# A change to a kernel

A Trainium2 kernel in raw Bass. Each change is traced through the code before it is run; then its result is given, and at the end why.

## The kernel

This version passes the check below. Parts that the changes do not touch are left out, as marked.

~~~python
from contextlib import ExitStack
import concourse.bass as bass
from concourse import mybir
ALU = mybir.AluOpType
ACT = mybir.ActivationFunctionType
F32 = mybir.dt.float32
F16 = mybir.dt.float16
I32 = mybir.dt.int32
U32 = mybir.dt.uint32
AX_X = mybir.AxisListType.X
P = 128
T = 512
NT = T // P
PAD = 2
BLK = 32
TAPS = 3
LN_EPS = 1e-5
W_EPS = 1e-10
W_UP = 64.0
SEL_UP = 1024.0
SCALE = float(T) ** -0.5
X_BLK, XEXT_BLK, CONV_BLK, CEXT_BLK = range(4)
SOFTPOS_STEPS = 5
LN1_STEPS = 11
LN2_STEPS = 5
SCORE_BANK = (0, 1, 2, 3)
FFN_BANK = (4, 5, 0, 1)
QUERY_BANK = (2, 3, 4, 5)
ATTEND_BANK = (0, 1, 2, 3)
VALUE_BANK = (4, 5, 0, 1)
POOL_CHUNKS = (0, 1)
DVE_CHUNKS = (2, 3)
def lm_tower(nc, ids, emb, pos, conv_w, conv_b, spos0, spos1, w_qkv, b_qkv, w_out_t, b_out, w_ffn_t, b_ffn, out):
    B = out.shape[0]
    ctx = ExitStack()
    with ctx:
        def sb(name, shape, dt=F32):
            return ctx.enter_context(nc.sbuf_tensor(name, shape, dt))
        def sem(name):
            return ctx.enter_context(nc.semaphore(name))
# ... lines 41 to 48 left out
        conv_w_lo = sb("conv_w_lo", [P, TAPS, P], F16)
        spos_hi = sb("spos_hi", [P, 2, P], F16)
        spos_lo = sb("spos_lo", [P, 2, P], F16)
        w_qkv_sb = sb("w_qkv_sb", [P, 3 * NT, T])
        b_qkv_sb = sb("b_qkv_sb", [P, 3 * NT])
        w_out_sb = sb("w_out_sb", [P, NT, T])
        w_ffn_sb = sb("w_ffn_sb", [P, NT, T])
        b_out_sb = sb("b_out_sb", [P, T])
        b_ffn_sb = sb("b_ffn_sb", [P, T])
        b_wide = sb("b_wide", [P, 2, NT, P])
# ... lines 59 to 71 left out
        xe = sb("xe", [P, NT, P])
        ch_max = sb("ch_max", [P, 2, NT])
        ch_sum = sb("ch_sum", [P, 2, NT])
        ch_rcp = sb("ch_rcp", [P, 2, NT])
        shifted = sb("shifted", [P, NT, P])
        ch_exp = sb("ch_exp", [P, NT, P])
        sel = sb("sel", [P, NT, P])
        x_hi = sb("x_hi", [P, PAD + T], F16)
        x_lo = sb("x_lo", [P, PAD + T], F16)
        sel_hi = sb("sel_hi", [P, T], F16)
        sel_lo = sb("sel_lo", [P, T], F16)
# ... lines 83 to 90 left out
        nt_hi = sb("nt_hi", [P, NT, T], F16)
        nt_lo = sb("nt_lo", [P, NT, T], F16)
# ... lines 93 to 111 left out
        n2t_lo = sb("n2t_lo", [P, NT, T], F16)
        y = sb("y", [P, NT, T])
        below = y
        n_blocks = w_qkv_sb[:, 0:NT, :]
        n_t = w_qkv_sb[:, NT:2 * NT, :]
        p_blocks = w_qkv_sb[:, 2 * NT:, :]
        p_t = prob
        n2_blocks = w_out_sb[:, :, :]
        n2_t = n2
        h1_ffn_last, y_last = h_attn, n
        ln_eps = sb("ln_eps", [P, 1])
        spare = sb("spare", [P, 1])
        mm = [ctx.enter_context(nc.psum_tensor(f"mm{k}", [P, T], F32)) for k in range(6)]
        tp = mm[4:6]
        fr = [ctx.enter_context(nc.psum_tensor(f"fr{k}", [P, T], F32)) for k in range(2)]
# ... lines 127 to 147 left out
        idx_ready = sem("idx_ready")
        rows_gathered = sem("rows_gathered")
        xe_ready = sem("xe_ready")
        x_t_ready = sem("x_t_ready")
        h_x_ready = sem("h_x_ready")
        softpos_step = sem("softpos_step")
        ch_exp_ready = sem("ch_exp_ready")
        sel_t_ready = sem("sel_t_ready")
        sel_high = sem("sel_high")
        sel_split = sem("sel_split")
        x_split = sem("x_split")
# ... lines 159 to 162 left out
        h_ext_ready = sem("h_ext_ready")
# ... lines 164 to 166 left out
        n_ready = sem("n_ready")
        n_turned = sem("n_turned")
        n_moved = sem("n_moved")
        row_term_ready = sem("row_term_ready")
        h_attn_ready = sem("h_attn_ready")
        nt_ready, nt_high, nt_split = sem("nt_ready"), sem("nt_high"), sem("nt_split")
# ... lines 173 to 195 left out
        def half(j):
            return slice(j * P, (j + 1) * P)
        def chunk(moved, c):
            return moved.rearrange("p i (c j b) -> p c j i b", c=NT, j=NT)[:, c, :, :, :]
        def rows(tile):
            return tile.rearrange("p (j i b) -> p j i b", j=NT, i=NT)
        block = ctx.enter_context(nc.Block())
        @block.sync
        def _(sp):
            sp.sem_inc(y_stored, 64)
            sp.dma_start(ids_sb[:, :], ids).then_inc(ids_loaded, 16)
            def load_qk(c):
                for part in range(2):
                    sp.dma_start(w_qkv_sb[:, part * NT + c, :], w_qkv[part * T + c * P:part * T + (c + 1) * P, :]
                                 ).then_inc(qk_loaded[c], 16)
            load_qk(0)
            sp.dma_start(pos_sb[:, :, :], pos).then_inc(pos_loaded, 16)
            sp.dma_start(conv_w_sb[:, :, :], conv_w).then_inc(tower_loaded, 16)
            sp.dma_start(conv_b_sb[:, :], conv_b).then_inc(tower_loaded, 16)
            sp.dma_start(spos_sb[:, 0, :], spos0).then_inc(tower_loaded, 16)
            sp.dma_start(spos_sb[:, 1, :], spos1).then_inc(tower_loaded, 16)
            sp.dma_start(b_qkv_sb[:, :], b_qkv).then_inc(tower_loaded, 16)
            for c in range(1, NT):
                load_qk(c)
            sp.wait_ge(rows_gathered, 64)
            sp.dma_start(w_qkv_sb[:, 2 * NT:, :],
                         w_qkv[2 * T:, :].rearrange("(c p) t -> p c t", p=P)).then_inc(out_loaded, 16)
            sp.dma_start(w_out_sb[:, :, :], w_out_t.rearrange("(c p) t -> p c t", p=P)).then_inc(out_loaded, 16)
            sp.dma_start(b_out_sb[:, :], b_out.partition_broadcast(P)).then_inc(out_loaded, 16)
            sp.dma_start(w_ffn_sb[:, :, :], w_ffn_t.rearrange("(c p) t -> p c t", p=P)).then_inc(ffn_loaded, 16)
            sp.dma_start(b_ffn_sb[:, :], b_ffn.partition_broadcast(P)).then_inc(ffn_loaded, 16)
            def move_blocks(dst, src, turned, b, moved):
                sp.wait_ge(turned, 4 * b + 4)
                for i in range(NT):
                    for m in range(NT):
                        sp.dma_start(dst[m * BLK:(m + 1) * BLK, i, :], src[i * BLK:(i + 1) * BLK, m, :]
                                     ).then_inc(moved, 16)
            def store_rows(b):
                for j in range(NT):
                    sp.wait_ge(y_ready, 4 * b + (j + 5))
                    sp.dma_start(out[b, half(j), :], y[:, j, :]).then_inc(y_stored, 16)
            def batch(b, prev, tower):
                move_blocks(p_t, p_blocks, p_turned, b, p_moved)
                if prev:
                    store_rows(b - 1)
                if tower:
                    move_blocks(n_t, n_blocks, n_turned, b, n_moved)
                move_blocks(n2_t, n2_blocks, n2_turned, b, n2_moved)
            batch(0, False, True)
            with sp.Fori(1, B - 2) as b:
                batch(b, True, True)
            batch(B - 2, True, False)
            store_rows(B - 2)
            for j in range(NT):
                sp.wait_ge(y_ready, 4 * (B - 1) + (j + 5))
                sp.dma_start(out[B - 1, half(j), :], y_last[:, j, :]).then_inc(y_stored, 16)
            sp.wait_ge(y_stored, 64 * (B + 1))
        @block.gpsimd
        def _(pool):
            nc.gpsimd.memset(ident[:, :], 0.0).then_inc(ident_zeroed, 1)
            nc.gpsimd.memset(x_hi[:, 0:PAD], 0.0).then_inc(pads_zeroed, 1)
            nc.gpsimd.memset(x_lo[:, 0:PAD], 0.0).then_inc(pads_zeroed, 1)
            nc.gpsimd.memset(ones[:, :], 1.0).then_inc(consts_ready, 1)
            nc.gpsimd.memset(ln_eps[:, :], LN_EPS).then_inc(consts_ready, 1)
            pool.wait_ge(ident_zeroed, 1)
            nc.gpsimd.affine_select(out=ident[:, :], in_=ident[:, :], compare_op=ALU.not_equal, fill=1.0,
                                    base=0, pattern=[[-1, P]], channel_multiplier=1).then_inc(consts_ready, 1)
            pool.wait_ge(ids_loaded, 16)
            def take_ids(b):
                nc.gpsimd.tensor_copy(idx[:, :], ids_sb[:, bass.ts(b, NT)]).then_inc(idx_ready, 1)
            def gather():
                for c in range(NT):
                    nc.gpsimd.indirect_dma_start(
                        out=gathered_sb[:, c, :], out_offset=None, in_=emb,
                        in_offset=bass.IndirectOffsetOnAxis(ap=idx[:, c:c + 1], axis=0)
                    ).then_inc(rows_gathered, 16)
            def add_attention_bias(j):
                nc.gpsimd.tensor_tensor(out=h_attn[:, j, :], in0=h[:, j, :], in1=attn_bias[:, :],
                                        op=ALU.add).then_inc(h_attn_ready, 1)
            def add_ffn_bias(b):
                pool.wait_ge(y_ready, 4 * b + 4)
                for j in range(NT):
                    pool.wait_ge(h1_ready, 4 * b + (j + 1))
                    nc.gpsimd.tensor_tensor(out=h1_ffn[:, j, :], in0=h1[:, j, :], in1=b_ffn_sb[:, :],
                                            op=ALU.add).then_inc(h1_ffn_ready, 1)
# ... lines 281 to 290 left out
            take_ids(2)
            pool.wait_ge(idx_ready, 3)
            gather()
            pool.wait_ge(bias_ready, 4)
            pool.wait_ge(ffn_loaded, 32)
            pool.wait_ge(n_ready, 4)
            for j in range(NT):
                add_attention_bias(j)
            def low(dst, src, hi, high_done, at, done):
                pool.wait_ge(high_done, at)
                nc.gpsimd.tensor_tensor(out=rows(dst), in0=src, in1=rows(hi), op=ALU.subtract).then_inc(done, 1)
            def batch(b, prev, gather_next):
                pool.wait_ge(n_ready, 4 * b + 8)
                for j in range(NT - 1):
                    pool.wait_ge(h1_begun, 4 * b + (j + 1))
                    add_attention_bias(j)
                if gather_next:
                    pool.wait_ge(xe_ready, b + 3)
                    take_ids(b + 3)
                    pool.wait_ge(idx_ready, b + 4)
                pool.wait_ge(h1_begun, 4 * b + 4)
                add_attention_bias(NT - 1)
                if prev:
                    for c in POOL_CHUNKS:
                        low(n2t_lo[:, c, :], chunk(n2_t, c), n2t_hi[:, c, :], n2t_high, 4 * b + (c - 3), n2t_split)
                    for c in POOL_CHUNKS:
                        low(nt_lo[:, c, :], chunk(n_t, c), nt_hi[:, c, :], nt_high, 4 * b + (c + 5), nt_split)
                if gather_next:
                    gather()
                for c in POOL_CHUNKS:
                    low(pt_lo[:, c, :], chunk(p_t, c), pt_hi[:, c, :], pt_high, 4 * b + (c + 1), pt_split)
                add_ffn_bias(b)
            batch(0, False, True)
            with pool.Fori(1, B - 3) as b:
                batch(b, True, True)
            batch(B - 3, True, False)
            batch(B - 2, True, False)
            for c in POOL_CHUNKS:
                low(n2t_lo[:, c, :], chunk(n2_t, c), n2t_hi[:, c, :], n2t_high, 4 * (B - 2) + (c + 1), n2t_split)
            for j in range(NT):
                pool.wait_ge(h1_ready, 4 * (B - 1) + (j + 1))
                nc.gpsimd.tensor_tensor(out=h1_ffn_last[:, j, :], in0=h1[:, j, :], in1=b_ffn_sb[:, :],
                                        op=ALU.add).then_inc(h1_ffn_ready, 1)
        @block.tensor
        def _(pe):
            def transpose4(dst, src, done):
                for c in range(NT):
                    last = nc.tensor.transpose(dst[:, half(c)], src(c), ident[:, :])
                last.then_inc(done, 1)
# ... lines 340 to 345 left out
            def x_transpose(f):
                pe.wait_ge(xe_ready, f + 1)
                transpose4(fr[0], lambda c: xe[:, c, :], x_t_ready)
            def sel_transpose(f, w):
                pe.wait_ge(softpos_step, SOFTPOS_STEPS * (2 * f + (w + 1)))
                transpose4(fr[1], lambda c: sel[:, c, :], sel_t_ready)
            def convolution(f):
                pe.wait_ge(x_split, f + 1)
                for k in range(TAPS):
                    nc.tensor.matmul(fr[0][:, :], conv_w_hi[:, k, :], x_hi[:, k:k + T], start=(k == 0), stop=False)
                    nc.tensor.matmul(fr[0][:, :], conv_w_hi[:, k, :], x_lo[:, k:k + T], start=False, stop=False)
                    last = nc.tensor.matmul(fr[0][:, :], conv_w_lo[:, k, :], x_hi[:, k:k + T],
                                            start=False, stop=(k == TAPS - 1))
                last.then_inc(conv_ready, 1)
            def conv_transpose(f):
                pe.wait_ge(h_conv_ready, f + 1)
                transpose4(fr[1], lambda c: h[:, CONV_BLK, half(c)], conv_t_ready)
            def extension(f, w):
                pe.wait_ge(sel_split, 2 * f + (w + 1))
                if w == 0:
                    pe.wait_ge(h_conv_ready, f + 1)
# ... lines 367 to 372 left out
            def nt_transpose(f, j, bank):
                pe.wait_ge(n_ready, 4 * f + 4)
                transpose4(bank, lambda c: n[:, c, half(j)], nt_ready)
# ... lines 376 to 379 left out
            def values(b, j):
                split_product(mm[VALUE_BANK[j]], lambda c: nt_hi[:, c, half(j)], lambda c: nt_lo[:, c, half(j)],
                              lambda c: vo_hi[:, c, :], lambda c: vo_lo[:, c, :], v_ready)
            def scores(b, j):
                if j < 2:
                    pe.wait_ge(v_split, 4 * b + (j + 3))
                if j == 0:
                    pe.wait_ge(q_split, 4 * b + 4)
                split_product(mm[SCORE_BANK[j]], lambda c: q_hi[:, c, half(j)], lambda c: q_lo[:, c, half(j)],
                              lambda c: nt_hi[:, c, :], lambda c: nt_lo[:, c, :], scores_ready)
# ... lines 390 to 491 left out
            def batch(b, prev, tower):
                f, g = b + 1, b + 2
                scores(b, 0)
                if tower:
                    pe.wait_ge(h_ext_ready, 2 * g)
                    x_transpose(g)
                scores(b, 1)
                if tower:
                    sel_transpose(g, 0)
                scores(b, 2)
                scores(b, 3)
                if not prev:
                    pe.wait_ge(x_split, g + 1)
                    pe.wait_ge(sel_split, 2 * g + 1)
                    for j in range(NT):
                        nt_transpose(f, j, (fr + tp)[j])
                    pe.wait_ge(nt_split, 4 * f + 2)
                if tower:
                    convolution(g)
                if prev:
                    ffn(b - 1, 0, 4 * b)
# ... lines 513 to 592 left out
        def _(act):
            def high(dst, src, ready, ready_at, done, bias=None):
                act.wait_ge(ready, ready_at)
                if bias is None:
                    nc.scalar.activation(dst, src, ACT.Copy).then_inc(done, 1)
                else:
                    nc.scalar.activation(dst, src, ACT.Identity, bias=bias).then_inc(done, 1)
            def channel_exp(f, w):
                act.wait_ge(softpos_step, SOFTPOS_STEPS * (2 * f + w) + 2)
                nc.scalar.activation(ch_exp[:, :, :], shifted[:, :, :], ACT.Exp).then_inc(ch_exp_ready, 1)
            def store_x(f):
                act.wait_ge(x_t_ready, f + 1)
                nc.scalar.activation(x_hi[:, PAD:], fr[0][:, :], ACT.Copy)
                if not (isinstance(f, int) and f == 0):
                    act.wait_ge(h_attn_ready, 4 * f - 3)
                nc.scalar.activation(h[:, X_BLK, :], fr[0][:, :], ACT.Copy).then_inc(h_x_ready, 1)
            def sel_half(f, w):
                act.wait_ge(sel_t_ready, 2 * f + (w + 1))
                nc.scalar.activation(sel_hi[:, :], fr[1][:, :], ACT.Copy, scale=SEL_UP).then_inc(sel_high, 1)
            def store_conv(f):
                act.wait_ge(conv_ready, f + 1)
                if not (isinstance(f, int) and f == 0):
                    act.wait_ge(h_attn_ready, 4 * f)
                nc.scalar.activation(h[:, CONV_BLK, :], fr[0][:, :], ACT.Identity, bias=conv_b_sb[:, :],
                                     scale=1.0 / W_UP).then_inc(h_conv_ready, 1)
            def store_ext(f, w):
                act.wait_ge(ext_ready, 2 * f + (w + 1))
                blk = XEXT_BLK if w == 0 else CEXT_BLK
                nc.scalar.activation(h[:, blk, :], fr[0][:, :], ACT.Copy, scale=1.0 / (W_UP * SEL_UP)
                                     ).then_inc(h_ext_ready, 1)
            def rsqrt_guess(out_ln, out_rs, var, ready, ready_at, done, done_at):
                act.wait_ge(ready, ready_at)
                nc.scalar.activation(out_ln, var, ACT.Ln, bias=ln_eps[:, :]).then_inc(done, 1)
                act.wait_ge(done, done_at)
                nc.scalar.activation(out_rs, out_ln, ACT.Exp, scale=-0.5).then_inc(done, 1)
            def ln1_guess(f):
                rsqrt_guess(rstd1[:, 0, :], rstd1[:, 1, :], mv1[:, :, 1], ln1_step, LN1_STEPS * f + 8,
                            ln1_root, 2 * f + 1)
            def ln2_guess(b, j):
                rsqrt_guess(rstd2[:, 0, j:j + 1], rstd2[:, 1, j:j + 1], mv2[:, j, 1:2],
                            ln2_step, LN2_STEPS * (4 * b + j) + 2, ln2_root, 2 * (4 * b + j) + 1)
            def nt_half(f, j, bank):
                high(nt_hi[:, j, :], bank[:, :], nt_ready, 4 * f + (j + 1), nt_high)
            def ln1_normalise(f, blocks):
                act.wait_ge(n_scale_ready, f + 1)
                for j in blocks:
                    nc.scalar.activation(n[:, j, :], h[:, j, :], ACT.Identity, bias=rstd1[:, 4, j:j + 1],
                                         scale=rstd1[:, 3, j:j + 1]).then_inc(n_ready, 1)
            def ln2_normalise(b, j):
                act.wait_ge(n2_scale_ready, 4 * b + (j + 1))
                nc.scalar.activation(n2[:, j, :], h1[:, j, :], ACT.Identity, bias=rstd2[:, 4, j:j + 1],
                                     scale=rstd2[:, 3, j:j + 1]).then_inc(n2_ready, 1)
            def nt_half_moved(b, c):
                high(rows(nt_hi[:, c, :]), chunk(n_t, c), n_moved, 256 * b, nt_high)
            def pt_half_moved(b, c):
                high(rows(pt_hi[:, c, :]), chunk(p_t, c), p_moved, 256 * b + 256, pt_high)
            def n2t_half_moved(b, c):
                high(rows(n2t_hi[:, c, :]), chunk(n2_t, c), n2_moved, 256 * b + 256, n2t_high)
            def query_half(b, j):
                high(q_hi[:, j, :], mm[QUERY_BANK[j]][:, :], q_ready, 4 * b + (j + 1), q_high,
                     bias=q_bias[:, j:j + 1])
            def value_half(b, j):
                high(v_hi[:, j, :], mm[VALUE_BANK[j]][:, :], v_ready, 4 * b + (j + 1), v_high)
            def score_exp(b, j):
                act.wait_ge(shift_step, 3 * (4 * b + j) + 3)
                nc.scalar.activation(prob[:, j, :], mm[SCORE_BANK[j]][:, :], ACT.Exp, bias=s_bias[:, j:j + 1],
                                     scale=SCALE, accum_out=p_sum[:, j:j + 1]).then_inc(prob_ready, 1)
            def prob_half(b, j):
                high(pt_hi[:, :, half(j)], fr[j % 2][:, :].rearrange("p (c k) -> p c k", c=NT),
                     pt_ready, j + 1, pt_high)
# ... lines 663 to 672 left out
            def merged_half(dst, j, at):
                high(dst[:, j, :], mm[j][:, :], merged_ready, at + j + 1, merged_hi)
# ... lines 675 to 714 left out
            def begin_h1(b):
                act.wait_ge(h_attn_ready, 4 * b + 4)
                for j in range(NT):
                    nc.scalar.activation(h1[:, j, :], h_attn[:, j, :], ACT.Copy).then_inc(h1_begun, 1)
            def batch(b, prev, tower, embed_next):
                f, g = b + 1, b + 2
                if prev:
                    act.wait_ge(h1_ffn_ready, 4 * b)
                    act.wait_ge(n2_ready, 4 * b)
                begin_h1(b)
                if tower:
                    store_x(g)
                score_exp(b, 0)
                if tower:
                    sel_half(g, 0)
                score_exp(b, 1)
                if prev:
                    for c in range(NT):
                        n2t_half_moved(b - 1, c)
                score_exp(b, 2)
                score_exp(b, 3)
                if tower and prev:
                    store_conv(g)
                for c in range(NT):
                    if prev:
                        nt_half_moved(b, c)
                    else:
                        nt_half(f, c, (fr + tp)[c])
                if tower and not prev:
                    store_conv(g)
                if tower:
                    store_ext(g, 0)
                    channel_exp(g, 1)
                query_half(f, 0)
                if tower:
                    sel_half(g, 1)
                query_half(f, 1)
                if tower:
                    store_ext(g, 1)
                for c in range(NT):
                    pt_half_moved(b, c)
                if tower:
                    ln1_guess(g)
                query_half(f, 2)
                if tower:
                    ln1_normalise(g, (0,))
                query_half(f, 3)
                if tower:
                    ln1_normalise(g, (1, 2, 3))
                ln2_guess(b, 0)
                ln2_normalise(b, 0)
                ln2_guess(b, 1)
                ln2_normalise(b, 1)
                ln2_guess(b, 2)
                ln2_normalise(b, 2)
                ln2_guess(b, 3)
                value_half(f, 0)
                ln2_normalise(b, 3)
                value_half(f, 1)
                value_half(f, 2)
                value_half(f, 3)
                if embed_next:
                    channel_exp(g + 1, 0)
            batch(0, False, True, True)
            with act.Fori(1, B - 3) as b:
                batch(b, True, True, True)
            batch(B - 3, True, True, False)
            batch(B - 2, True, False, False)
            last, before = B - 1, B - 2
            act.wait_ge(h1_ffn_ready, 4 * last)
            act.wait_ge(n2_ready, 4 * last)
            begin_h1(last)
            score_exp(last, 0)
# ... lines 788 to 796 left out
            ln2_guess(last, 0)
            act.wait_ge(n2t_split, 4 * last)
            ln2_normalise(last, 0)
            ln2_guess(last, 1)
# ... lines 801 to 809 left out
        def _(dve):
            def low(dst, src, hi, high_done, at, done, bias=None):
                dve.wait_ge(high_done, at)
                if bias is None:
                    nc.vector.tensor_tensor(out=dst, in0=src, in1=hi, op=ALU.subtract).then_inc(done, 1)
                else:
                    nc.vector.scalar_tensor_tensor(out=dst, in0=src, scalar=bias, in1=hi, op0=ALU.add,
                                                   op1=ALU.subtract).then_inc(done, 1)
            def embed(f):
                dve.wait_ge(rows_gathered, 64 * (f + 1))
                if isinstance(f, int) and f == 0:
                    dve.wait_ge(pos_loaded, 16)
                nc.vector.scalar_tensor_tensor(out=xe[:, :, :], in0=gathered_sb[:, :, :], scalar=float(P) ** 0.5,
                                               in1=pos_sb[:, :, :], op0=ALU.mult, op1=ALU.add).then_inc(xe_ready, 1)
            def channel_shift(f, w):
                at = SOFTPOS_STEPS * (2 * f + w)
                if w == 0:
                    dve.wait_ge(xe_ready, f + 1)
                    src = xe[:, :, :]
                else:
                    dve.wait_ge(conv_t_ready, f + 1)
                    src = fr[1][:, :].rearrange("p (c k) -> p c k", c=NT)
                nc.vector.reduce_max(ch_max[:, w, :], src, AX_X).then_inc(softpos_step, 1)
                dve.wait_ge(softpos_step, at + 1)
                nc.vector.tensor_tensor(out=shifted[:, :, :], in0=src,
                                        in1=ch_max[:, w, :].unsqueeze(2).to_broadcast([P, NT, P]),
                                        op=ALU.subtract).then_inc(softpos_step, 1)
            def channel_softmax(f, w):
                at = SOFTPOS_STEPS * (2 * f + w)
                dve.wait_ge(ch_exp_ready, 2 * f + (w + 1))
                nc.vector.reduce_sum(ch_sum[:, w, :], ch_exp[:, :, :], AX_X).then_inc(softpos_step, 1)
                dve.wait_ge(softpos_step, at + 3)
                nc.vector.reciprocal(ch_rcp[:, w, :], ch_sum[:, w, :]).then_inc(softpos_step, 1)
                dve.wait_ge(softpos_step, at + 4)
                nc.vector.tensor_tensor(out=sel[:, :, :], in0=ch_exp[:, :, :],
                                        in1=ch_rcp[:, w, :].unsqueeze(2).to_broadcast([P, NT, P]),
                                        op=ALU.mult).then_inc(softpos_step, 1)
            def x_rest(f):
                low(x_lo[:, PAD:], fr[0][:, :], x_hi[:, PAD:], h_x_ready, f + 1, x_split)
            def sel_rest(f, w):
                dve.wait_ge(sel_high, 2 * f + (w + 1))
                nc.vector.scalar_tensor_tensor(out=sel_lo[:, :], in0=fr[1][:, :], scalar=SEL_UP, in1=sel_hi[:, :],
                                               op0=ALU.mult, op1=ALU.subtract).then_inc(sel_split, 1)
            def ln1_stats(blk):
                nc.vector.bn_stats(stats1[:, blk, :], h[:, blk, :]).then_inc(ln1_step, 1)
            def ln1_finish_stats(f):
                dve.wait_ge(ln1_step, LN1_STEPS * f + 4)
                nc.vector.memset(spare[:, :], 0.0)
                for j in range(NT):
                    nc.vector.bn_aggr(mv1[:, j, :], stats1[:, j, :]).then_inc(ln1_step, 1)
            def refine(r, var, root, root_at, step, at):
                dve.wait_ge(root, root_at)
                nc.vector.scalar_tensor_tensor(out=r[2], in0=var, scalar=LN_EPS, in1=r[1], op0=ALU.add,
                                               op1=ALU.mult).then_inc(step, 1)
                dve.wait_ge(step, at + 1)
                nc.vector.scalar_tensor_tensor(out=r[2], in0=r[2], scalar=-0.5, in1=r[1], op0=ALU.mult,
                                               op1=ALU.mult).then_inc(step, 1)
                dve.wait_ge(step, at + 2)
                return nc.vector.scalar_tensor_tensor(out=r[3], in0=r[2], scalar=1.5, in1=r[1], op0=ALU.add,
                                                      op1=ALU.mult)
# ... lines 870 to 878 left out
            def query_row_terms(b, tiles):
                for j in tiles:
                    if j == 0:
                        dve.wait_ge(n_ready, 4 * b + 4)
                    else:
                        dve.wait_ge(row_term_ready, 4 * b + j)
# ... lines 885 to 887 left out
            def nt_rest(f, j, bank):
                low(nt_lo[:, j, :], bank[:, :], nt_hi[:, j, :], nt_high, 4 * f + (j + 1), nt_split)
            def turn_blocks(dst, src, j, ready, ready_at, turned):
                dve.wait_ge(ready, ready_at)
                nc.vector.transpose(dst.rearrange("p m (c j b) -> p j c m b", c=NT, j=NT)[:, j, :, :, :].bitcast(U32),
                                    src[:, j, :].rearrange("p (c m a) -> p c m a", c=NT, m=NT).bitcast(U32)
                                    ).then_inc(turned, 1)
            def turn_n(b, j):
                turn_blocks(n_blocks, n, j, n_ready, 4 * b + (j + 1), n_turned)
            def turn_p(b, j):
                turn_blocks(p_blocks, prob, j, prob_ready, 4 * b + (j + 1), p_turned)
            def turn_n2(b, j):
                turn_blocks(n2_blocks, n2, j, n2_ready, 4 * b + (j + 1), n2_turned)
            def nt_rest_moved(b, c):
                low(rows(nt_lo[:, c, :]), chunk(n_t, c), rows(nt_hi[:, c, :]), nt_high, 4 * b + (c + 5), nt_split)
            def pt_rest_moved(b, c):
                low(rows(pt_lo[:, c, :]), chunk(p_t, c), rows(pt_hi[:, c, :]), pt_high, 4 * b + (c + 1), pt_split)
            def n2t_rest_moved(b, c):
                low(rows(n2t_lo[:, c, :]), chunk(n2_t, c), rows(n2t_hi[:, c, :]), n2t_high, 4 * b + (c + 1), n2t_split)
            def query_rest(b, j):
                low(q_lo[:, j, :], mm[QUERY_BANK[j]][:, :], q_hi[:, j, :], q_high, 4 * b + (j + 1), q_split,
                    bias=q_bias[:, j:j + 1])
            def value_rest(b, j):
                low(v_lo[:, j, :], mm[VALUE_BANK[j]][:, :], v_hi[:, j, :], v_high, 4 * b + (j + 1), v_split)
            def score_shift(b, j):
                at = 3 * (4 * b + j)
                dve.wait_ge(scores_ready, 4 * b + (j + 1))
                if j == 0:
                    dve.wait_ge(row_term_ready, 4 * b + 4)
                nc.vector.reduce_max(s_max[:, j:j + 1], mm[SCORE_BANK[j]][:, :], AX_X).then_inc(shift_step, 1)
                dve.wait_ge(shift_step, at + 1)
                nc.vector.tensor_tensor(out=s_top[:, j:j + 1], in0=s_max[:, j:j + 1], in1=row_term[:, j:j + 1],
                                        op=ALU.add).then_inc(shift_step, 1)
                dve.wait_ge(shift_step, at + 2)
                nc.vector.tensor_scalar(s_bias[:, j:j + 1], row_term[:, j:j + 1], s_top[:, j:j + 1], SCALE,
                                        ALU.subtract, ALU.mult).then_inc(shift_step, 1)
            def prob_rest(b, j):
                low(pt_lo[:, :, half(j)], fr[j % 2][:, :].rearrange("p (c k) -> p c k", c=NT),
                    pt_hi[:, :, half(j)], pt_high, 4 * b + (j + 1), pt_split)
# ... lines 927 to 950 left out
            def n2_rest(b, j):
                low(n2t_lo[:, :, half(j)], fr[j % 2][:, :].rearrange("p (c k) -> p c k", c=NT),
                    n2t_hi[:, :, half(j)], n2t_high, 4 * b + (j + 1), n2t_split)
# ... lines 954 to 962 left out
            def merged_rest(dst, dst_hi, j, at):
                low(dst[:, j, :], mm[j][:, :], dst_hi[:, j, :], merged_hi, at + j + 1, merged_split)
# ... lines 965 to 1047 left out
            channel_softmax(1, 1)
            dve.wait_ge(h_ext_ready, 3)
            ln1_stats(XEXT_BLK)
            value_rest(0, 0)
            sel_rest(1, 1)
            value_rest(0, 1)
            value_rest(0, 2)
            dve.wait_ge(h_ext_ready, 4)
            ln1_stats(CEXT_BLK)
            ln1_finish_stats(1)
            ln1_scale(1)
            value_rest(0, 3)
            embed(2)
            channel_shift(2, 0)
            def batch(b, prev, tower, embed_next):
                f, g = b + 1, b + 2
                if tower:
                    channel_softmax(g, 0)
                score_shift(b, 0)
                if tower:
                    x_rest(g)
                turn_p(b, 0)
                score_shift(b, 1)
                if tower:
                    sel_rest(g, 0)
                turn_p(b, 1)
                score_shift(b, 2)
# ... lines 1075 to 1083 left out
                else:
                    for c in range(NT):
                        nt_rest(f, c, (fr + tp)[c])
                if tower:
                    channel_shift(g, 1)
                if prev:
                    add_ffn(b - 1, 0)
# ... lines 1091 to 1098 left out
                if tower:
                    dve.wait_ge(h_ext_ready, 2 * g + 1)
                    ln1_stats(XEXT_BLK)
                if prev:
# ... lines 1103 to 1136 left out
                value_rest(f, 1)
                value_rest(f, 2)
                if embed_next:
                    embed(g + 1)
                value_rest(f, 3)
                if embed_next:
                    channel_shift(g + 1, 0)
            batch(0, False, True, True)
            with dve.Fori(1, B - 3) as b:
                batch(b, True, True, True)
            batch(B - 3, True, True, False)
            batch(B - 2, True, False, False)
            last, before = B - 1, B - 2
            score_shift(last, 0)
            score_shift(last, 1)
# ... lines 1152 to 1184 left out
def kernel(x, L0_tok_emb_table, L0_tok_conv_w, L0_tok_conv_b, L0_tok_spos0, L0_tok_spos1, L0_attn_w_qkv,
# ... lines 1186 to 1189 left out
    B = x.shape[0]
# ... lines 1191 to 1207 left out
    for name, a in cols:
        a = np.ascontiguousarray(a)
        arrays[f"in_{name}"] = a
        args.append(nc.dram_tensor(f"in_{name}", a.shape, mybir.dt.from_np(a.dtype), kind="ExternalInput").ap())
    args.append(nc.dram_tensor("out_h", (B, T, T), F32, kind="ExternalOutput").ap())
# ... lines 1213 to 1216 left out
~~~

## The check

Each version is built for the chip and then run in the instruction-level simulator with its race detector on. The run must end, and the outputs must be finite and agree with the reference within bounds. A version can fail by a data race, a semaphore race, a deadlock, NaN or inf, wrong values, a read of memory that it has not written, or a refusal by the build. The simulator fills memory that was never written with NaN and refuses most reads of bytes that still belong to an earlier tile.

## Change 1, to the kernel above

~~~diff
--- before.py
+++ after.py
@@ -49,10 +49,11 @@
         conv_w_lo = sb("conv_w_lo", [P, TAPS, P], F16)
         spos_hi = sb("spos_hi", [P, 2, P], F16)
         spos_lo = sb("spos_lo", [P, 2, P], F16)
-        w_qkv_sb = sb("w_qkv_sb", [P, 3 * NT, T])
+        w_sb = sb("w_sb", [P, 5 * NT, T])
+        w_qkv_sb = w_sb[:, 0:3 * NT, :]
         b_qkv_sb = sb("b_qkv_sb", [P, 3 * NT])
-        w_out_sb = sb("w_out_sb", [P, NT, T])
-        w_ffn_sb = sb("w_ffn_sb", [P, NT, T])
+        w_out_sb = w_sb[:, 3 * NT:4 * NT, :]
+        w_ffn_sb = w_sb[:, 4 * NT:5 * NT, :]
         b_out_sb = sb("b_out_sb", [P, T])
         b_ffn_sb = sb("b_ffn_sb", [P, T])
         b_wide = sb("b_wide", [P, 2, NT, P])
@@ -112,11 +113,13 @@
         n2t_lo = sb("n2t_lo", [P, NT, T], F16)
         y = sb("y", [P, NT, T])
         below = y
-        n_blocks = w_qkv_sb[:, 0:NT, :]
-        n_t = w_qkv_sb[:, NT:2 * NT, :]
-        p_blocks = w_qkv_sb[:, 2 * NT:, :]
+        def wide_room(at):
+            return w_sb[:, at:at + 6, :].rearrange("p c t -> p (c t)").rearrange("p (m x) -> p m x", m=NT)
+        n_blocks, n_t = wide_room(0), wide_room(6)
+        X_PART, SEL_PART = slice(T, T + P), slice(T + P, T + 2 * P)
+        p_blocks = w_out_sb
         p_t = prob
-        n2_blocks = w_out_sb[:, :, :]
+        n2_blocks = w_ffn_sb
         n2_t = n2
         h1_ffn_last, y_last = h_attn, n
         ln_eps = sb("ln_eps", [P, 1])
@@ -150,8 +153,9 @@
         xe_ready = sem("xe_ready")
         x_t_ready = sem("x_t_ready")
         h_x_ready = sem("h_x_ready")
-        softpos_step = sem("softpos_step")
-        ch_exp_ready = sem("ch_exp_ready")
+        softpos_step = [sem(f"softpos_step{w}") for w in range(2)]
+        ch_exp_ready = [sem(f"ch_exp_ready{w}") for w in range(2)]
+        front_turned = sem("front_turned")
         sel_t_ready = sem("sel_t_ready")
         sel_high = sem("sel_high")
         sel_split = sem("sel_split")
@@ -197,6 +201,8 @@
             return slice(j * P, (j + 1) * P)
         def chunk(moved, c):
             return moved.rearrange("p i (c j b) -> p c j i b", c=NT, j=NT)[:, c, :, :, :]
+        def front(part):
+            return n_t[:, :, part].rearrange("p i (j b) -> p j i b", j=NT)
         def rows(tile):
             return tile.rearrange("p (j i b) -> p j i b", j=NT, i=NT)
         block = ctx.enter_context(nc.Block())
@@ -234,17 +240,20 @@
                 for j in range(NT):
                     sp.wait_ge(y_ready, 4 * b + (j + 5))
                     sp.dma_start(out[b, half(j), :], y[:, j, :]).then_inc(y_stored, 16)
-            def batch(b, prev, tower):
+            def batch(b, prev, tower, front_next):
                 move_blocks(p_t, p_blocks, p_turned, b, p_moved)
                 if prev:
                     store_rows(b - 1)
+                if front_next:
+                    sp.wait_ge(front_turned, 2 * b + 2)
                 if tower:
                     move_blocks(n_t, n_blocks, n_turned, b, n_moved)
                 move_blocks(n2_t, n2_blocks, n2_turned, b, n2_moved)
-            batch(0, False, True)
-            with sp.Fori(1, B - 2) as b:
-                batch(b, True, True)
-            batch(B - 2, True, False)
+            batch(0, False, True, True)
+            with sp.Fori(1, B - 3) as b:
+                batch(b, True, True, True)
+            batch(B - 3, True, True, False)
+            batch(B - 2, True, False, False)
             store_rows(B - 2)
             for j in range(NT):
                 sp.wait_ge(y_ready, 4 * (B - 1) + (j + 5))
@@ -304,25 +313,32 @@
                 for j in range(NT - 1):
                     pool.wait_ge(h1_begun, 4 * b + (j + 1))
                     add_attention_bias(j)
+                e = b + (4 if prev else 3)
                 if gather_next:
-                    pool.wait_ge(xe_ready, b + 3)
-                    take_ids(b + 3)
-                    pool.wait_ge(idx_ready, b + 4)
+                    pool.wait_ge(xe_ready, e)
+                    take_ids(e)
+                    pool.wait_ge(idx_ready, e + 1)
                 pool.wait_ge(h1_begun, 4 * b + 4)
                 add_attention_bias(NT - 1)
                 if prev:
                     for c in POOL_CHUNKS:
                         low(n2t_lo[:, c, :], chunk(n2_t, c), n2t_hi[:, c, :], n2t_high, 4 * b + (c - 3), n2t_split)
                     for c in POOL_CHUNKS:
-                        low(nt_lo[:, c, :], chunk(n_t, c), nt_hi[:, c, :], nt_high, 4 * b + (c + 5), nt_split)
+                        low(nt_lo[:, c, :], chunk(n_t[:, :, 0:T], c), nt_hi[:, c, :], nt_high, 4 * b + (c + 5), nt_split)
                 if gather_next:
                     gather()
                 for c in POOL_CHUNKS:
                     low(pt_lo[:, c, :], chunk(p_t, c), pt_hi[:, c, :], pt_high, 4 * b + (c + 1), pt_split)
+                if not prev:
+                    pool.wait_ge(xe_ready, 4)
+                    take_ids(4)
+                    pool.wait_ge(idx_ready, 5)
+                    gather()
                 add_ffn_bias(b)
             batch(0, False, True)
-            with pool.Fori(1, B - 3) as b:
+            with pool.Fori(1, B - 4) as b:
                 batch(b, True, True)
+            batch(B - 4, True, False)
             batch(B - 3, True, False)
             batch(B - 2, True, False)
             for c in POOL_CHUNKS:
@@ -347,7 +363,7 @@
                 pe.wait_ge(xe_ready, f + 1)
                 transpose4(fr[0], lambda c: xe[:, c, :], x_t_ready)
             def sel_transpose(f, w):
-                pe.wait_ge(softpos_step, SOFTPOS_STEPS * (2 * f + (w + 1)))
+                pe.wait_ge(softpos_step[w], SOFTPOS_STEPS * (f + 1))
                 transpose4(fr[1], lambda c: sel[:, c, :], sel_t_ready)
             def convolution(f):
                 pe.wait_ge(x_split, f + 1)
@@ -492,11 +508,11 @@
             def batch(b, prev, tower):
                 f, g = b + 1, b + 2
                 scores(b, 0)
-                if tower:
+                if not prev:
                     pe.wait_ge(h_ext_ready, 2 * g)
                     x_transpose(g)
                 scores(b, 1)
-                if tower:
+                if not prev:
                     sel_transpose(g, 0)
                 scores(b, 2)
                 scores(b, 3)
@@ -506,6 +522,8 @@
                     for j in range(NT):
                         nt_transpose(f, j, (fr + tp)[j])
                     pe.wait_ge(nt_split, 4 * f + 2)
+                if tower and prev:
+                    pe.wait_ge(h_ext_ready, 2 * g)
                 if tower:
                     convolution(g)
                 if prev:
@@ -598,8 +616,8 @@
                 else:
                     nc.scalar.activation(dst, src, ACT.Identity, bias=bias).then_inc(done, 1)
             def channel_exp(f, w):
-                act.wait_ge(softpos_step, SOFTPOS_STEPS * (2 * f + w) + 2)
-                nc.scalar.activation(ch_exp[:, :, :], shifted[:, :, :], ACT.Exp).then_inc(ch_exp_ready, 1)
+                act.wait_ge(softpos_step[w], SOFTPOS_STEPS * f + 2)
+                nc.scalar.activation(ch_exp[:, :, :], shifted[:, :, :], ACT.Exp).then_inc(ch_exp_ready[w], 1)
             def store_x(f):
                 act.wait_ge(x_t_ready, f + 1)
                 nc.scalar.activation(x_hi[:, PAD:], fr[0][:, :], ACT.Copy)
@@ -607,8 +625,15 @@
                     act.wait_ge(h_attn_ready, 4 * f - 3)
                 nc.scalar.activation(h[:, X_BLK, :], fr[0][:, :], ACT.Copy).then_inc(h_x_ready, 1)
             def sel_half(f, w):
-                act.wait_ge(sel_t_ready, 2 * f + (w + 1))
-                nc.scalar.activation(sel_hi[:, :], fr[1][:, :], ACT.Copy, scale=SEL_UP).then_inc(sel_high, 1)
+                act.wait_ge(sel_t_ready, 2 * f + (w + 1) if isinstance(f, int) and f < 2 or w == 0 else f + 4)
+                nc.scalar.activation(sel_hi[:, :], fr[1][:, :], ACT.Copy).then_inc(sel_high, 1)
+            def store_x_moved(b):
+                act.wait_ge(n_moved, 256 * b)
+                nc.scalar.activation(rows(x_hi[:, PAD:]), front(X_PART), ACT.Copy)
+                act.wait_ge(h_attn_ready, 4 * b + 5)
+                nc.scalar.activation(rows(h[:, X_BLK, :]), front(X_PART), ACT.Copy).then_inc(h_x_ready, 1)
+            def sel_half_moved(b):
+                nc.scalar.activation(rows(sel_hi[:, :]), front(SEL_PART), ACT.Copy).then_inc(sel_high, 1)
             def store_conv(f):
                 act.wait_ge(conv_ready, f + 1)
                 if not (isinstance(f, int) and f == 0):
@@ -643,7 +668,7 @@
                 nc.scalar.activation(n2[:, j, :], h1[:, j, :], ACT.Identity, bias=rstd2[:, 4, j:j + 1],
                                      scale=rstd2[:, 3, j:j + 1]).then_inc(n2_ready, 1)
             def nt_half_moved(b, c):
-                high(rows(nt_hi[:, c, :]), chunk(n_t, c), n_moved, 256 * b, nt_high)
+                high(rows(nt_hi[:, c, :]), chunk(n_t[:, :, 0:T], c), n_moved, 256 * b, nt_high)
             def pt_half_moved(b, c):
                 high(rows(pt_hi[:, c, :]), chunk(p_t, c), p_moved, 256 * b + 256, pt_high)
             def n2t_half_moved(b, c):
@@ -716,16 +741,21 @@
                 act.wait_ge(h_attn_ready, 4 * b + 4)
                 for j in range(NT):
                     nc.scalar.activation(h1[:, j, :], h_attn[:, j, :], ACT.Copy).then_inc(h1_begun, 1)
-            def batch(b, prev, tower, embed_next):
-                f, g = b + 1, b + 2
+            def batch(b, prev, tower, front_next, embed_next):
+                f, g, e = b + 1, b + 2, b + 3
                 if prev:
                     act.wait_ge(h1_ffn_ready, 4 * b)
                     act.wait_ge(n2_ready, 4 * b)
                 begin_h1(b)
-                if tower:
+                if tower and prev:
+                    store_x_moved(b)
+                    sel_half_moved(b)
+                elif tower:
                     store_x(g)
+                if front_next and prev:
+                    channel_exp(e, 0)
                 score_exp(b, 0)
-                if tower:
+                if not prev:
                     sel_half(g, 0)
                 score_exp(b, 1)
                 if prev:
@@ -740,7 +770,8 @@
                         nt_half_moved(b, c)
                     else:
                         nt_half(f, c, (fr + tp)[c])
-                if tower and not prev:
+                if not prev:
+                    channel_exp(e, 0)
                     store_conv(g)
                 if tower:
                     store_ext(g, 0)
@@ -773,13 +804,12 @@
                 value_half(f, 1)
                 value_half(f, 2)
                 value_half(f, 3)
-                if embed_next:
-                    channel_exp(g + 1, 0)
-            batch(0, False, True, True)
-            with act.Fori(1, B - 3) as b:
-                batch(b, True, True, True)
-            batch(B - 3, True, True, False)
-            batch(B - 2, True, False, False)
+            batch(0, False, True, True, True)
+            with act.Fori(1, B - 4) as b:
+                batch(b, True, True, True, True)
+            batch(B - 4, True, True, True, False)
+            batch(B - 3, True, True, False, False)
+            batch(B - 2, True, False, False, False)
             last, before = B - 1, B - 2
             act.wait_ge(h1_ffn_ready, 4 * last)
             act.wait_ge(n2_ready, 4 * last)
@@ -819,37 +849,55 @@
                 dve.wait_ge(rows_gathered, 64 * (f + 1))
                 if isinstance(f, int) and f == 0:
                     dve.wait_ge(pos_loaded, 16)
+                if not (isinstance(f, int) and f < 4):
+                    dve.wait_ge(front_turned, 2 * f - 6)
                 nc.vector.scalar_tensor_tensor(out=xe[:, :, :], in0=gathered_sb[:, :, :], scalar=float(P) ** 0.5,
                                                in1=pos_sb[:, :, :], op0=ALU.mult, op1=ALU.add).then_inc(xe_ready, 1)
             def channel_shift(f, w):
-                at = SOFTPOS_STEPS * (2 * f + w)
+                at = SOFTPOS_STEPS * f
                 if w == 0:
                     dve.wait_ge(xe_ready, f + 1)
                     src = xe[:, :, :]
                 else:
                     dve.wait_ge(conv_t_ready, f + 1)
                     src = fr[1][:, :].rearrange("p (c k) -> p c k", c=NT)
-                nc.vector.reduce_max(ch_max[:, w, :], src, AX_X).then_inc(softpos_step, 1)
-                dve.wait_ge(softpos_step, at + 1)
+                nc.vector.reduce_max(ch_max[:, w, :], src, AX_X).then_inc(softpos_step[w], 1)
+                dve.wait_ge(softpos_step[w], at + 1)
                 nc.vector.tensor_tensor(out=shifted[:, :, :], in0=src,
                                         in1=ch_max[:, w, :].unsqueeze(2).to_broadcast([P, NT, P]),
-                                        op=ALU.subtract).then_inc(softpos_step, 1)
+                                        op=ALU.subtract).then_inc(softpos_step[w], 1)
             def channel_softmax(f, w):
-                at = SOFTPOS_STEPS * (2 * f + w)
-                dve.wait_ge(ch_exp_ready, 2 * f + (w + 1))
-                nc.vector.reduce_sum(ch_sum[:, w, :], ch_exp[:, :, :], AX_X).then_inc(softpos_step, 1)
-                dve.wait_ge(softpos_step, at + 3)
-                nc.vector.reciprocal(ch_rcp[:, w, :], ch_sum[:, w, :]).then_inc(softpos_step, 1)
-                dve.wait_ge(softpos_step, at + 4)
-                nc.vector.tensor_tensor(out=sel[:, :, :], in0=ch_exp[:, :, :],
-                                        in1=ch_rcp[:, w, :].unsqueeze(2).to_broadcast([P, NT, P]),
-                                        op=ALU.mult).then_inc(softpos_step, 1)
+                at = SOFTPOS_STEPS * f
+                dve.wait_ge(ch_exp_ready[w], f + 1)
+                nc.vector.reduce_sum(ch_sum[:, w, :], ch_exp[:, :, :], AX_X).then_inc(softpos_step[w], 1)
+                dve.wait_ge(softpos_step[w], at + 3)
+                nc.vector.reciprocal(ch_rcp[:, w, :], ch_sum[:, w, :]).then_inc(softpos_step[w], 1)
+                dve.wait_ge(softpos_step[w], at + 4)
+                if w == 1 and not (isinstance(f, int) and f < 2):
+                    last = isinstance(f, int) and f == B - 1
+                    dve.wait_ge(front_turned, 2 * f - (4 if last else 2))
+                nc.vector.scalar_tensor_tensor(out=sel[:, :, :], in0=ch_exp[:, :, :], scalar=SEL_UP,
+                                               in1=ch_rcp[:, w, :].unsqueeze(2).to_broadcast([P, NT, P]),
+                                               op0=ALU.mult, op1=ALU.mult).then_inc(softpos_step[w], 1)
             def x_rest(f):
                 low(x_lo[:, PAD:], fr[0][:, :], x_hi[:, PAD:], h_x_ready, f + 1, x_split)
             def sel_rest(f, w):
                 dve.wait_ge(sel_high, 2 * f + (w + 1))
-                nc.vector.scalar_tensor_tensor(out=sel_lo[:, :], in0=fr[1][:, :], scalar=SEL_UP, in1=sel_hi[:, :],
-                                               op0=ALU.mult, op1=ALU.subtract).then_inc(sel_split, 1)
+                nc.vector.tensor_tensor(out=sel_lo[:, :], in0=fr[1][:, :], in1=sel_hi[:, :],
+                                        op=ALU.subtract).then_inc(sel_split, 1)
+            def x_rest_moved(b):
+                low(rows(x_lo[:, PAD:]), front(X_PART), rows(x_hi[:, PAD:]), h_x_ready, b + 3, x_split)
+            def sel_rest_moved(b):
+                dve.wait_ge(sel_high, 2 * b + 5)
+                nc.vector.tensor_tensor(out=rows(sel_lo[:, :]), in0=front(SEL_PART), in1=rows(sel_hi[:, :]),
+                                        op=ALU.subtract).then_inc(sel_split, 1)
+            def turn_front(f):
+                for tile, part, ready, at in ((xe, X_PART, xe_ready, f + 1),
+                                              (sel, SEL_PART, softpos_step[0], SOFTPOS_STEPS * (f + 1))):
+                    dve.wait_ge(ready, at)
+                    nc.vector.transpose(n_blocks[:, :, part].rearrange("p m (j b) -> p j m b", j=NT).bitcast(U32),
+                                        tile[:, :, :].rearrange("p j (m a) -> p j m a", m=NT).bitcast(U32)
+                                        ).then_inc(front_turned, 1)
             def ln1_stats(blk):
                 nc.vector.bn_stats(stats1[:, blk, :], h[:, blk, :]).then_inc(ln1_step, 1)
             def ln1_finish_stats(f):
@@ -893,13 +941,13 @@
                                     src[:, j, :].rearrange("p (c m a) -> p c m a", c=NT, m=NT).bitcast(U32)
                                     ).then_inc(turned, 1)
             def turn_n(b, j):
-                turn_blocks(n_blocks, n, j, n_ready, 4 * b + (j + 1), n_turned)
+                turn_blocks(n_blocks[:, :, 0:T], n, j, n_ready, 4 * b + (j + 1), n_turned)
             def turn_p(b, j):
                 turn_blocks(p_blocks, prob, j, prob_ready, 4 * b + (j + 1), p_turned)
             def turn_n2(b, j):
                 turn_blocks(n2_blocks, n2, j, n2_ready, 4 * b + (j + 1), n2_turned)
             def nt_rest_moved(b, c):
-                low(rows(nt_lo[:, c, :]), chunk(n_t, c), rows(nt_hi[:, c, :]), nt_high, 4 * b + (c + 5), nt_split)
+                low(rows(nt_lo[:, c, :]), chunk(n_t[:, :, 0:T], c), rows(nt_hi[:, c, :]), nt_high, 4 * b + (c + 5), nt_split)
             def pt_rest_moved(b, c):
                 low(rows(pt_lo[:, c, :]), chunk(p_t, c), rows(pt_hi[:, c, :]), pt_high, 4 * b + (c + 1), pt_split)
             def n2t_rest_moved(b, c):
@@ -1059,16 +1107,24 @@
             value_rest(0, 3)
             embed(2)
             channel_shift(2, 0)
-            def batch(b, prev, tower, embed_next):
-                f, g = b + 1, b + 2
-                if tower:
+            def batch(b, prev, tower, front_next, embed_next):
+                f, g, e = b + 1, b + 2, b + 3
+                if not prev:
                     channel_softmax(g, 0)
+                elif front_next:
+                    channel_softmax(e, 0)
                 score_shift(b, 0)
-                if tower:
+                if tower and prev:
+                    x_rest_moved(b)
+                elif tower:
                     x_rest(g)
                 turn_p(b, 0)
                 score_shift(b, 1)
-                if tower:
+                if tower and prev:
+                    sel_rest_moved(b)
+                    if front_next:
+                        turn_front(e)
+                elif tower:
                     sel_rest(g, 0)
                 turn_p(b, 1)
                 score_shift(b, 2)
@@ -1084,6 +1140,11 @@
                 else:
                     for c in range(NT):
                         nt_rest(f, c, (fr + tp)[c])
+                if not prev:
+                    embed(e)
+                    channel_shift(e, 0)
+                    channel_softmax(e, 0)
+                    turn_front(e)
                 if tower:
                     channel_shift(g, 1)
                 if prev:
@@ -1137,15 +1198,16 @@
                 value_rest(f, 1)
                 value_rest(f, 2)
                 if embed_next:
-                    embed(g + 1)
+                    embed(e + 1)
                 value_rest(f, 3)
                 if embed_next:
-                    channel_shift(g + 1, 0)
-            batch(0, False, True, True)
-            with dve.Fori(1, B - 3) as b:
-                batch(b, True, True, True)
-            batch(B - 3, True, True, False)
-            batch(B - 2, True, False, False)
+                    channel_shift(e + 1, 0)
+            batch(0, False, True, True, True)
+            with dve.Fori(1, B - 4) as b:
+                batch(b, True, True, True, True)
+            batch(B - 4, True, True, True, False)
+            batch(B - 3, True, True, False, False)
+            batch(B - 2, True, False, False, False)
             last, before = B - 1, B - 2
             score_shift(last, 0)
             score_shift(last, 1)
~~~

### Trace

1. Hunks in order.
- `w_sb` of 20 rows replaces `w_qkv_sb`, `w_out_sb` and `w_ffn_sb`, which become views.
- `n_blocks` and `n_t` become [P, 4, 768] views. `p_blocks` moves to the `w_out` rows and `n2_blocks` to the `w_ffn` rows.
- Semaphores: `softpos_step` and `ch_exp_ready` become one per `w`; `front_turned` is new.
- `front` is a new view.
- SP: 768-column moves and a `front_turned` wait.
- Pool: gathers one batch further ahead.
- PE: x and sel(w=0) transposes only in batch 0; the `h_ext_ready` wait moves to before `convolution`.
- ACT: `store_x_moved`, `sel_half_moved`, a moved `channel_exp`, new `sel_t_ready` counts.
- DVE: `turn_front`, moved rests, `SEL_UP` folded into `sel`, a new embed order, one more peeled batch.

2. Space and views. Before, 12 + 4 + 4 rows of 2 KiB gave 40960 bytes per partition; now 20 rows give 40960. `wide_room(0)` is rows 0..5, 3072 elements as 4 × 768, and `wide_room(6)` is rows 6..11. `p_blocks` is 12..15 and `n2_blocks` is 16..19. No two overlap.

3. Are the weights dead when overwritten? `turn_p(0, 0)` writes the `w_out` rows after `prob_ready` 1. `score_exp(0, 0)` follows `begin_h1(0)`, which waits `h_attn_ready` 4, and Pool makes that after `pool.wait_ge(bias_ready, 4)`. Prologue `value_rest(0, *)` also precedes it on DVE. `turn_front(3)` writes rows 0..5 later in DVE's batch 0, and the move into rows 6..11 follows `n_turned`. The `w_ffn` rows are overwritten at `turn_n2(0, 0)`, late in batch 0. Their reader sits in lines left out (the prologue), so nothing printed shows a later read of them; the printed ACT batch names no `w_ffn_sb`.

4. Data layout of the front. `turn_front` puts xe[i·32+b, j, m·32+a] at n_blocks[i·32+a, m, 512+j·32+b]. `move_blocks` copies partition block i, slot m to partition block m, slot i, giving n_t[m·32+a, i, 512+j·32+b]. `front` reads p j i b and `rows` writes (j i b), so channel m·32+a receives token 128j+32i+b. That equals the old PE transpose. The `sel` part, columns 640..767, behaves alike.

5. Which f is moved when? Batch 0 turns f=3 and `front_turned` is 2; batch b turns b+3 and reaches 2b+2, which is SP's wait. The move ends at `n_moved` 256(b+1). `store_x_moved(b)` waits 256b, so it reads the move of batch b-1, f = b+2 = g. At b=1 that is f=3, the first one turned. At B-3 it is f=B-1, turned in batch B-4. Batch B-3 moves stale but written front columns that nobody reads.

6. Is the front overwritten early? `turn_front(e)` writes `n_blocks` while batch b-1's move could still be reading it. DVE has just passed `x_rest_moved(b)`, waiting `h_x_ready` b+3, and ACT raised that after `act.wait_ge(n_moved, 256 * b)`. The opposite hazard is the move of batch b overwriting `n_t` under front readers. It needs `n_turned` 4b+4, from `turn_n`, which waits for ACT's `n_ready`; both engines' front reads precede these on their strictly FIFO queues.

7. Do `x_hi` and `sel_hi` lose protection with `x_transpose`'s wait gone? Their readers for g-1 are the convolution and extensions. ACT has already passed `store_conv(g-1)` and `store_ext(g-1, 1)`, each waiting for PE's completion. `sel_rest(g-1, 1)` raised `sel_split` before that last extension. So ACT may overwrite. For `fr[0]`, `pe.wait_ge(h_ext_ready, 2 * g)` now stands before `convolution(g)`. `fr[1]` is next written by `conv_transpose(g)`; its last reader was covered by `sel_split`.

8. `sel`, `ch_exp` and `shifted` are shared by two values of w. In batch b: `channel_softmax(e, 0)`, `turn_front(e)`, `channel_shift(g, 1)`, `channel_softmax(g, 1)`, then `channel_shift(e+1, 0)`. Before `sel` is rewritten for w=1, DVE waits 2g-2 = 2b+2, exactly after `turn_front(e)`. At f=B-1, b=B-3, the wait is 2f-4 = 2B-6, the final count 2(B-4)+2. At B-4, 2(B-2)-2 = 2B-6 also matches. Next batch's w=0 write follows `sel_rest(g, 1)`, hence PE's transpose. ACT rewrites `ch_exp` for w=1 only after shift(g,1) on DVE, behind the w=0 reads; for w=0 the shift is behind the w=1 reads. `shifted` is rewritten after the corresponding `ch_exp_ready`.

9. Counts. Each `softpos_step[w]` gains 5 per f, so 5f+1..5f+5 fit the waits. `sel_t_ready` gives 1..4 for f=0,1, then 5 and 6 for f=2, then 7 for f=3: f+4. `sel_high` remains two per f, and 2b+5 = 2g+1. `h_x_ready` b+3 = g+1. `h_attn_ready` 4b+5 equals the old 4g-3.

10. Gather pipeline. Batch 0: Pool takes ids 3 at `xe_ready` 3, and ids 4 at `xe_ready` 4. Batch 1 takes ids 5 at `xe_ready` 5, produced by embed(4) at the end of DVE batch 0. Batch b takes b+4; `idx_ready` e+1 fits. Last is b=B-5, id B-1. `embed_next` is also true through B-5, embedding b+4. `embed(f)` waits 2f-6: f=4 gives 2, already met. `embed(3)` overwrites xe(2) after `x_rest(2)`, hence after `x_transpose(2)`.

11. Can it lock? In batch 0 DVE waits for `channel_exp(3, 0)` after all `nt_rest`; ACT issues it after all `nt_half`, before `store_conv(2)`, and needs `rows_gathered` 256. Pool's gather(3) precedes its `pt` waits. In batch b, DVE starts at `ch_exp_ready[0]`. ACT needs `n_moved` 256b and `h_attn_ready` 4b+5, both reachable from batch b-1's work plus `begin_h1(b)`. Neither needs a DVE result of batch b. SP's store waits are met in DVE batch b-1. No cycle appears. The peeling needs B of at least 6; B comes from the input and its value is not printed.

12. Legality and values. `scalar_tensor_tensor` takes an SBUF broadcast in1, as the removed `tensor_tensor` did. The new transpose is [P,4,4,32] with 32×32 blocks, the size the Trainium skill gives for VectorE's transpose. `sel` holds at most about 1024, inside fp16. `sel_half` drops `scale=SEL_UP`, `sel_rest` drops its multiply, and `store_ext` still divides by `W_UP * SEL_UP`: consistent.

13. Weighing. Counts agree at the first, middle and last batches. The riskiest new access is `turn_front` writing `n_blocks` behind the previous move; it is closed by `act.wait_ge(n_moved, 256 * b)` through `h_x_ready`. What remains open is the unseen `w_ffn_sb` reader and B. The forecast is a pass.

Verdict before the run: it passes the check (chance of passing: 83 in 100).

### Result

The version passed the check.

## Why change 1 passed

A near version deadlocked:

~~~text
DeadlockException: Deadlock detected!
simulate(): machine quiescent with 30 timeline(s) still parked — deadlock:
  core 0 I-1365: parked on SemWait { wait: SyncWait { sync_type: semaphore, id: 130, ant_name: Some("softpos_step1"), wait_mode: sem_ge_reg, wait_value: None, wait_reg: Some("PE_tmp_1362") }, receive_overhead_ns: 29 }
  core 0 I-251: parked on SemWait { wait: SyncWait { sync_type: semaphore, id: 183, ant_name: Some("y_ready"), wait_mode: sem_ge_imm, wait_value: Some(119), wait_reg: None }, receive_overhead_ns: 0 }
[cut]
~~~

From that version to this one:

~~~diff
--- before.py
+++ after.py
@@ -875,5 +875,6 @@
                 dve.wait_ge(softpos_step[w], at + 4)
                 if w == 1 and not (isinstance(f, int) and f < 2):
-                    dve.wait_ge(front_turned, 2 * f - 2)
+                    last = isinstance(f, int) and f == B - 1
+                    dve.wait_ge(front_turned, 2 * f - (4 if last else 2))
                 nc.vector.scalar_tensor_tensor(out=sel[:, :, :], in0=ch_exp[:, :, :], scalar=SEL_UP,
                                                in1=ch_rcp[:, w, :].unsqueeze(2).to_broadcast([P, NT, P]),
~~~

The weakest place is the count that `channel_softmax(f, 1)` awaits before it overwrites `sel`, because `turn_front` runs one time fewer than the general formula expects at the end.

DVE's `batch(b, ...)` calls `turn_front(e)` with e = b + 3, two increments each, under `not prev` in batch 0 and under `front_next` after it. The calls turn f = 3 to B - 1, the last in batch B - 4, so `front_turned` ends at 2(B - 3) = 2B - 6. In batch B - 3, g = B - 1, and `2 * f - 2` asks for 2B - 4, a value that nothing ever produces. The changed line `dve.wait_ge(front_turned, 2 * f - (4 if last else 2))` asks for 2B - 6 there, which the last turn has met. At f = B - 2 it asks for 2B - 6 as well, met by `turn_front(B - 1)` earlier in batch B - 4.

The near version differs only in that line. Its message names the consequences: a wait on `softpos_step1`, through register `PE_tmp_1362`, which fits `sel_transpose(f, 1)` lacking the fifth increment, and a `y_ready` wait for 119. The part shown does not print the DVE wait itself, so that link is likely. The rule comes from the code: a wait must not exceed the increments its producer issues.

On a chip. No chip run of this version is shown, and a pass in the simulator leaves that open.

The trace in hindsight. Step 8 decided it: it sets the last wait, 2B - 6, against the final count 2(B - 4) + 2, and checks batch B - 4 too. Step 11 holds a false statement: it says "SP's store waits are met in DVE batch b-1". In batch b, `store_rows(b - 1)` awaits `y_ready` 4b + 1 to 4b + 4, and the calls `ffn(b - 1, 0, 4 * b)` on PE and `add_ffn(b - 1, 0)` on DVE stand in batch b itself, so those waits are met in batch b. The conclusion of step 11, that nothing locks, still held in the run. Steps 3 and 13 left the `w_ffn_sb` reader open, and the pass settles it for the simulator; B was unprinted.

To carry over. When a producer moves ahead by a batch and its last trips are peeled off, compare every wait on its semaphore in the last batches with the total number of increments actually issued.
